# A change to a kernel

A Trainium2 kernel in raw Bass. Each change is traced through the code before it is run; then its result is given, and at the end why.

## The inputs

The reference program's inputs, by name, type and shape:

~~~text
L0_attn_a_inputs_q: float32 [8, 512, 256]
L0_attn_a_Wq: float32 [256, 256]
L0_attn_a_bq: float32 [256]
L0_attn_a_Wk: float32 [256, 256]
L0_attn_a_bk: float32 [256]
L0_attn_a_Wv: float32 [256, 256]
L0_attn_a_bv: float32 [256]
L0_attn_a_Wo: float32 [256, 256]
L0_attn_a_bo: float32 [256]
L0_attn_b_in_proj_w: float32 [1024, 256]
L0_attn_b_conv_w: float32 [512, 512, 4]
L0_attn_b_conv_b: float32 [512]
L0_attn_b_dt_w: float32 [512, 512]
L0_attn_b_dt_b: float32 [512]
L0_attn_b_A_log: float32 [512, 16]
L0_attn_b_D: float32 [512]
L0_attn_b_B_w: float32 [16, 512]
L0_attn_b_C_w: float32 [16, 512]
L0_attn_b_out_w: float32 [256, 512]
L0_ffn_Wr: float32 [256, 8]
L0_ffn_br: float32 [8]
L0_ffn_W1: float32 [8, 256, 512]
L0_ffn_b1: float32 [8, 512]
L0_ffn_W2: float32 [8, 512, 256]
L0_ffn_b2: float32 [8, 256]
~~~

## The kernel

This version passes the check below. Parts that the changes do not touch are left out, as marked.

~~~python
from contextlib import ExitStack
import concourse.bass as bass
from concourse import mybir
P = 128
BATCH, SEQ, D = 8, 512, 256
TOK = BATCH * SEQ
NCH = TOK // P
CPB = SEQ // P
KD = D // P
HEAD = 16
HPT = P // HEAD
E, HID = 8, 512
KH = HID // P
DI, NS, TAPS = 512, 16, 4
KI = DI // P
TILES = NCH + E - 1
TURNS = TILES // 2
# ... lines 18 to 23 stand in the diff
I32 = mybir.dt.int32
U32 = mybir.dt.uint32
# ... lines 26 to 28 left out
ds = bass.DynSlice
RC, RA, AHEAD = 2, 5, 3
# ... lines 31 to 64 stand in the diff
RING, WR = 4, 4
EARLY = 8
# ... lines 67 to 73 left out
Z_LAST, Y_LAST, OUT_LAST = (7, 4, 7, 4), (5, 0, 1, 7), (2, 3, 6, 4)
def h_buffers():
    free, use = [0.0] * 7, []
# ... lines 77 to 86 left out
V_TOK, V_PMAX, NV = 0, 1, 2
ROW = D + 2
# ... lines 89 to 98 left out
def build(nc, T):
    with ExitStack() as ctx:
        sems = {}
        def S(name):
            if name not in sems:
                sems[name] = ctx.enter_context(nc.semaphore(name))
            return sems[name]
# ... lines 106 to 110 left out
        mean, rstd, pmax = scales[:, :, 0], scales[:, :, 1], vals[:, :, V_PMAX]
        cst = sb("cst", [P, C_ALL])
        stats = sb("stats", [P, NCH, 6])
        nw = [sb(f"nw{i}", [P, NCH]) for i in range(4)]
# ... lines 115 to 118 left out
        tapw = sb("tapw", [P, TAPS, KD, DI])
# ... lines 120 to 124 left out
        mvec = sb("mvec", [P, 3, KI])
# ... lines 126 to 155 left out
        a_xt = s.take(KD * SEQ).rearrange("p (k t) -> p k t", k=KD)
        a_eq = s.take(KD * SEQ).rearrange("p (k t) -> p k t", k=KD)
        a_rq = s.take(KD * SEQ).rearrange("p (k t) -> p k t", k=KD)
        a_qf = s.take(KD * SEQ).rearrange("p (k t) -> p k t", k=KD)
# ... lines 160 to 165 left out
        a_ot = s.take(KD * SEQ).rearrange("p (k t) -> p k t", k=KD)
# ... lines 167 to 170 left out
        f_xt = [s.take(KD * SEQ).rearrange("p (k t) -> p k t", k=KD) for _ in range(2)]
# ... lines 172 to 196 left out
        u_raw = [s.take(KI * SEQ) for _ in range(2)]
        m_u = [u.rearrange("p (k t) -> p k t", k=KI) for u in u_raw]
        m_dt = [s.take(KI * SEQ).rearrange("p (k t) -> p k t", k=KI) for _ in range(2)]
        m_sz = s.take(KI * SEQ).rearrange("p (k t) -> p k t", k=KI)
        m_xt = [s.take(KD * (SEQ + PAD)).rearrange("p (k t) -> p k t", k=KD) for _ in range(2)]
        m_wt = [s.take(CPB * DI).rearrange("p (c d) -> p c d", c=CPB) for _ in range(2)]
        m_dbt = [s.take(CPB * DI).rearrange("p (c d) -> p c d", c=CPB) for _ in range(2)]
        m_a = [s.take(SEQ) for _ in range(RA)]
# ... lines 205 to 210 stand in the diff
        halves = [[w.rearrange("p c d -> p (c d)")[:, i * KD * SEQ:(i + 1) * KD * SEQ].rearrange("p (k t) -> p k t", k=KD)
# ... lines 212 to 217 stand in the diff
        ps = [ctx.enter_context(nc.psum_tensor(f"ps{i}", [P, 512], F32)) for i in range(8)]
        xs = [nc.dram_tensor(f"rows{r}", (TOK + 1, ROW), F32, kind="Internal").ap() for r in range(2)]
        c_rows = [nc.dram_tensor(f"c_rows{i}", (NS, SEQ), F32, kind="Internal").ap() for i in range(2)]
# ... lines 221 to 227 stand in the diff
            return 16 * (LINKS * (i // NS) + (i % NS - 2) // 2 + 1)
        def z_bank(b, o):
            return ps[(Z_LAST if b == BATCH - 1 else Z_BANK)[o]]
        def dt_bank(n, o):
            return ps[DT_BANK[o] if n else DT_FIRST[o]]
# ... lines 233 to 240 left out
        def _(sp):
# ... lines 242 to 251 left out
            sp.dma_start(mvec[:, :, :], T["mvec"]).then_inc(S("ld_m"), 16)
            def store_rows(r, b):
                at = kept(b) if r else b * CPB
                sp.dma_start(xs[r][b * SEQ:(b + 1) * SEQ, 0:D].rearrange("(c p) d -> p c d", p=P),
                             x[:, at:at + CPB, :]).then_inc(S(f"f{r}_rows"), 16)
            def scales_out(r):
                half = RING * SEQ
                sp.wait_ge(S("f_scales"), r + 1)
                for i in range(2):
                    lo = half * (i ^ r)
                    sp.dma_start(xs[r][lo:lo + half, D:ROW].rearrange("(c p) v -> p c v", p=P),
# ... lines 263 to 283 left out
            for k in range(TAPS - 1):
                send_tap(k)
            send_w1(0)
            send_tap(TAPS - 1)
            sp.wait_ge(S("f0_st0"), 16 * (TURNS + 1))
            sp.wait_ge(S("f0_st1"), 16 * TURNS)
            for b in range(BATCH):
                sp.dma_start(x[:, b * CPB:(b + 1) * CPB, :],
                             x_mid[b * SEQ:(b + 1) * SEQ].rearrange("(c p) d -> p c d", p=P))\
# ... lines 293 to 297 left out
            for b in range(BATCH):
                sp.wait_ge(S("m_cst"), 16 * (b + 1))
                for n in range(NS):
# ... lines 301 to 305 left out
                        store_c(b + 1)
# ... lines 307 to 320 stand in the diff
                    if b == BATCH - 1 and n == NS - 2:
# ... lines 322 to 327 stand in the diff
                            sp.wait_ge(S("m_y0"), KI * (BATCH - 1))
                        sp.dma_start(staged[k], xs[1][k * SEQ:(k + 1) * SEQ, 0:D].rearrange("(c p) d -> p c d", p=P))\
                            .then_inc(S(f"ld_back{k // 2}"), 16)
# ... lines 331 to 335 left out
            sp.wait_ge(S("f1_st0"), 16 * (TURNS + 1))
            sp.wait_ge(S("f1_st1"), 16 * TURNS)
        @block.gpsimd
        def _(g):
# ... lines 340 to 344 left out
            for r in range(2):
                g.dma_start(xs[r][TOK:TOK + 1], zero_row[0:1, :]).then_inc(S("row_zeroed"), 16)
            def a_bias(b):
                g.wait_ge(S("a_xn"), b + 1)
                xv = x[:, ds(CPB * b, CPB) if not isinstance(b, int) else slice(CPB * b, CPB * b + CPB), :]
                g.tensor_tensor(xv, xv, bo.unsqueeze(1).to_broadcast([P, CPB, D]), ALU.add).then_inc(S("a_bias"), 1)
# ... lines 351 to 354 left out
            def gather(r, j):
                g.indirect_dma_start(out=t_x[j % XB], out_offset=None, in_=xs[r],
                                     in_offset=bass.IndirectOffsetOnAxis(ap=idx[:, j:j + 1], axis=0))\
                    .then_inc(S(f"f_x{j % XB}"), 16)
            def send_tiles(r):
# ... lines 360 to 365 left out
                for j in range(TILES):
                    k, par = j // 2, j % 2
                    g.wait_ge(S(f"f{r}_y{par}"), k + 1)
                    g.indirect_dma_start(out=x_mid if r == 0 else T["out"].rearrange("b s d -> (b s) d"),
# ... lines 370 to 374 left out
            send_tiles(0)
# ... lines 376 to 391 stand in the diff
                g.wait_ge(S("m_scan"), KI * (i + 1))
                g.wait_ge(S(f"m_cl{i % RC}"), 16 * (i // RC + 1))
                g.tensor_tensor(h, h, m_c[i % RC].unsqueeze(1).to_broadcast([P, KI, SEQ]), ALU.mult)\
                    .then_inc(S("m_cp"), 1)
            def add_on(i):
                first = i - i % NS + i % 2
                g.wait_ge(S("m_cp"), i + 1)
                if i - 2 > first:
                    g.wait_ge(S(f"m_chain{i % 2}"), chained(i - 2))
                g.dma_start(m_h[H[first]], m_h[H[i]], accum_op=ALU.add).then_inc(S(f"m_chain{i % 2}"), 16)
            for i in range(BATCH * NS - 1):
                c_product(i)
                if i % NS in NORM_AFTER and i // NS < BATCH - 2:
                    for c in range(CPB):
                        if i % NS == NORM_AFTER[c]:
# ... lines 407 to 412 stand in the diff
            send_tiles(1)
        @block.scalar
        def _(a):
# ... lines 416 to 432 left out
            def attention(b, before, more):
# ... lines 434 to 436 left out
                for k in range(KD):
                    a.activation(a_eq[:, k, :], ps[2 + k][:, :], ACT.Exp, bias=bq[:, k:k + 1])
                    last = a.activation(a_rq[:, k, :], ps[2 + k][:, :], ACT.Relu, bias=bq[:, k:k + 1])
# ... lines 440 to 491 left out
            def tap_copy(n):
                a.wait_ge(S("tap_mm"), n + 1)
                a.activation(tapw[:, n // KD, n % KD, :], ps[n % 2][:, :], ACT.Copy).then_inc(S("tapw"), 1)
            def feed(r):
                a.wait_ge(S("f_lg"), 2 * r + 1)
                a.activation(r_ex, r_lg, ACT.Exp).then_inc(S("f_ex"), 1)
                if r == 0:
# ... lines 499 to 504 left out
                    a.activation(mvec[:, 1, :], mvec[:, 1, :], ACT.Copy, scale=0.5).then_inc(S("m_aexp"), 1)
# ... lines 506 to 511 left out
                def relu(e, par, n):
                    a.wait_ge(S(f"f{r}_ht{par}"), n + 1)
                    a.wait_ge(S(f"f{r}_ymm{par}"), n)
                    for k in range(KH):
                        last = a.activation(t_ht[par][:, k, :], ps[4 + par][:, k * P:(k + 1) * P], ACT.Relu,
                                            bias=b1t[:, row(e), k:k + 1].rearrange("p a b -> p (a b)"))
# ... lines 518 to 537 left out
            for n in range(4, KD * TAPS):
                tap_copy(n)
            def m_norm(n, c):
                if c == 0:
                    a.wait_ge(S("m_stat0"), min(n, 1) + 1)
# ... lines 543 to 566 stand in the diff
                    a.wait_ge(S("m_cst"), 16 * n)
                a.activation(m_bc[0:2 * NS, :], ps[BC_BANK][0:2 * NS, :], ACT.Copy).then_inc(S("m_bchi"), 1)
            def m_utevac(n, o):
                a.wait_ge(S("m_utr"), KI * n + o + 1)
                a.activation(m_wt[n % 2][:, :, o * P:(o + 1) * P],
                             ps[UT_BANK[o]][:, :].rearrange("p (c d) -> p c d", c=CPB), ACT.Copy)\
                    .then_inc(S("m_utc"), 1)
            def m_thevac(n, o):
                dt = dt_bank(n, o)[:, :]
                a.wait_ge(S("m_dmm"), KI * n + o + 1)
                a.activation(dt, dt, ACT.Tanh, bias=mvec[:, 1, o:o + 1], scale=0.5).then_inc(S("m_th"), 1)
# ... lines 578 to 580 left out
                    a.wait_ge(S("m_omm"), 2 * b)
                a.activation(m_sz[:, o, :], z_bank(b, o)[:, :], ACT.Tanh, scale=0.5).then_inc(S("m_zth"), 1)
# ... lines 583 to 594 stand in the diff
                b, n, k = g // SLOTS, g % SLOTS // KI, g % KI
                if n == 0:
# ... lines 597 to 601 left out
            def m_input(i, c):
                b, n = i // NS, i % NS
                if n == 0 and c == 0:
                    a.wait_ge(S("m_wt"), KI * (b + 1))
                    a.wait_ge(S("m_btc"), b + 1)
                if i >= 2:
                    a.wait_ge(S("m_tr"), KI * (i - 1))
                a.activation(m_dbt[i % 2][:, c, :], m_wt[b % 2][:, c, :], ACT.Copy, bias=1e-6,
# ... lines 610 to 616 stand in the diff
                    m_bchi(n)
                if q in TH_AT:
                    m_thevac(n, TH_AT.index(q))
                if n < BATCH - 1 and q in XTC_AT:
                    m_xtcopy(n + 1, XTC_AT.index(q))
            a.wait_ge(S("m_zero"), 2)
            a.wait_ge(S("m_stat0"), 1)
# ... lines 624 to 626 left out
            for k in range(KD):
                m_xtcopy(0, k)
# ... lines 629 to 635 stand in the diff
                m_thevac(0, o)
                if o == 2:
# ... lines 638 to 641 left out
            for c in range(XN):
# ... lines 643 to 645 left out
            for c in range(XN, CPB):
# ... lines 647 to 649 left out
            for b in range(BATCH):
                for q in range(SLOTS):
# ... lines 652 to 656 left out
                    if b and q in SKIP_AT:
                        m_skip(b - 1, SKIP_AT.index(q))
# ... lines 659 to 668 left out
                    if q in zth_at:
                        m_zevac(b, zth_at.index(q))
# ... lines 671 to 676 left out
        def _(v):
# ... lines 678 to 686 left out
            def layer_norm_scales(lo=0, hi=NCH, done=0):
                me, m2e, mo, m2o = [stats[:, lo:hi, i] for i in (1, 2, 4, 5)]
# ... lines 689 to 809 left out
            v.scalar_tensor_tensor(out=wr[:, :, :], in0=ps[0][:, 0:E].unsqueeze(1).to_broadcast([P, KD, E]), scalar=-1.0 / D,
                                   in1=wr[:, :, :], op0=ALU.mult, op1=ALU.add).then_inc(S("weights"), 1)
            a_normalise(BATCH - 1)
            a_update(BATCH - 1)
            def feed(r, updated, n_updated):
# ... lines 815 to 829 left out
                v.tensor_tensor(lg, lg, top, ALU.subtract).then_inc(S("f_lg"), 1)
                link(v.tensor_tensor(eq, eq, cst[:, C_DESC:C_DESC + E].unsqueeze(1).to_broadcast([P, NCH, E]), ALU.mult))
                link(v.tensor_reduce(r_m2, eq, AX.X, ALU.max))
                v.tensor_tensor(r_oh.rearrange("p (e c) -> p c e", e=E), eq, r_m2.unsqueeze(2).to_broadcast([P, NCH, E]), ALU.is_equal)\
# ... lines 834 to 841 left out
                link(v.tensor_tensor_scan(out=r_te, data0=ones[:, 0:E], data1=r_tl, initial=0.0,
                                          op0=ALU.mult, op1=ALU.add))
                v.tensor_scalar(r_tc, r_te, CEIL, None, ALU.add)
                link(v.scalar_tensor_tensor(out=total[:, :, 0], in0=r_te, scalar=-1.0, in1=r_tl, op0=ALU.add,
                                            op1=ALU.subtract))
                link(v.tensor_tensor_scan(out=r_cum, data0=cst[:, C_RST:C_RST + E * RUN], data1=ps[6][:, 0:E * RUN],
                                          initial=0.0, op0=ALU.mult, op1=ALU.add))
                v.wait_ge(S("by_ones"), 3 * r + 3)
                link(v.tensor_tensor(pm, rank, cum[:, :, 0:NCH], ALU.add))
                link(v.tensor_tensor(pm, pm, oh, ALU.mult))
# ... lines 852 to 854 left out
                v.scalar_tensor_tensor(out=r_pf, in0=r_hi, scalar=-CEIL, in1=r_pf, op0=ALU.add, op1=ALU.subtract)\
# ... lines 856 to 858 left out
                for i in range(NCH // GROUP):
# ... lines 860 to 862 left out
                    v.tensor_tensor(r_lo[i % 2], cst[:, C_LANE:C_LANE + P].unsqueeze(1).to_broadcast([P, GROUP, P]),
                                    r_pf[:, cs].unsqueeze(2).to_broadcast([P, GROUP, P]), ALU.is_equal)
                    link(v.tensor_tensor(r_h[i % 2], iota.unsqueeze(1).to_broadcast([P, GROUP, COLS]),
                                         r_hi[:, cs].unsqueeze(2).to_broadcast([P, GROUP, COLS]), ALU.is_equal))
                    v.tensor_tensor(r_val[i % 2], r_h[i % 2].unsqueeze(2).to_broadcast([P, GROUP, NV, COLS]),
                                    vals[:, cs, :].unsqueeze(3).to_broadcast([P, GROUP, NV, COLS]), ALU.mult)\
                        .then_inc(S("f_hot"), 1)
                c2 = r_cmp2.rearrange("p (j e) -> p j e", e=E)
                link(v.tensor_tensor(c2, iota.unsqueeze(2).to_broadcast([P, COLS, E]),
                                     r_tc.unsqueeze(1).to_broadcast([P, COLS, E]), ALU.is_ge))
# ... lines 873 to 878 left out
                def norm(k, par):
                    j = 2 * k + par
                    uses = r * ((TILES - j % XB + XB - 1) // XB) + j // XB + 1
                    v.wait_ge(S(f"f_x{j % XB}"), 16 * uses)
# ... lines 883 to 889 stand in the diff
                                     min_val=0, max_val=E - 1)
                    v.wait_ge(S(f"f{r}_ymm{par}"), k + 1)
# ... lines 892 to 901 stand in the diff
                norm(0, 0)
                norm(0, 1)
                for k in range(TURNS):
                    norm(k + 1, 0)
                    bias(k, 0)
                    if k < TURNS - 1:
                        norm(k + 1, 1)
                    result(k, 0)
                    bias(k, 1)
                    result(k, 1)
                bias(TURNS, 0)
                result(TURNS, 0)
            feed(0, "a_xupd", BATCH)
            v.wait_ge(S("ld_mid0"), 16)
            def m_stats(lo, hi):
                first_stats(lo, hi)
                v.scalar_tensor_tensor(out=nw[2][:, lo:hi], in0=mean[:, lo:hi], scalar=-1.0, in1=rstd[:, lo:hi],
                                       op0=ALU.mult, op1=ALU.mult).then_inc(S("m_stat0"), 1)
            m_stats(0, CPB)
            v.wait_ge(S("m_aexp"), 3)
            link(v.tensor_scalar(far[:, :], a_neg[:, :, :].rearrange("p k s -> p (k s)"), -2.5, None, ALU.is_lt))
# ... lines 923 to 928 stand in the diff
            def m_btcopy(n):
                v.wait_ge(S("m_btr"), n + 1)
                v.tensor_copy(m_bt[n % 2][:, :, :], ps[BT_BANK][:, :].rearrange("p (c j) -> p c j", c=CPB)[:, :, 0:NS])\
                    .then_inc(S("m_btc"), 1)
            def m_weigh(n, o):
                w = m_wt[n % 2][:, :, o * P:(o + 1) * P]
                v.wait_ge(S("m_dtr"), KI * n + o + 1)
                v.wait_ge(S("m_utc"), KI * n + o + 1)
                dt = (ps[DTT_BANK[o]] if n else dt_bank(n, o))[:, :].rearrange("p (c d) -> p c d", c=CPB)
                v.scalar_tensor_tensor(out=w, in0=dt, scalar=0.5, in1=w, op0=ALU.mult, op1=ALU.mult).then_inc(S("m_wt"), 1)
            def m_gate(b, o):
                v.wait_ge(S("m_zth"), KI * b + o + 1)
                v.scalar_tensor_tensor(out=m_sz[:, o, :], in0=m_sz[:, o, :], scalar=1.0,
                                       in1=z_bank(b, o)[:, :], op0=ALU.add, op1=ALU.mult).then_inc(S("m_sz"), 1)
            def m_add_even(b, k):
                v.wait_ge(S("m_chain0"), 16 * LINKS * (b + 1))
                v.wait_ge(S("m_y0"), KI * b + k + 1)
                y = ps[Y_BANK[k]][:, :]
                v.tensor_tensor(y, y, m_h[H[NS * b]][:, k, :], ALU.add).then_inc(S("m_add0"), 1)
            def m_add_odd(b, k):
                v.wait_ge(S("m_chain1"), 16 * LINKS * (b + 1))
                v.wait_ge(S("m_add0"), KI * b + k + 1)
                y = ps[Y_BANK[k]][:, :]
                v.tensor_tensor(y, y, m_h[H[NS * b + 1]][:, k, :], ALU.add).then_inc(S("m_add1"), 1)
            def m_final(b, k):
                v.wait_ge(S("m_add1"), KI * b + k + 1)
                v.wait_ge(S("m_sz"), KI * b + k + 1)
                v.scalar_tensor_tensor(out=m_sz[:, k, :], in0=ps[Y_BANK[k]][:, :], scalar=0.5, in1=m_sz[:, k, :],
                                       op0=ALU.mult, op1=ALU.mult).then_inc(S("m_y"), 1)
            def m_update(b, h, bank):
# ... lines 959 to 972 stand in the diff
                    m_btcopy(n)
                if q in WT_AT:
                    m_weigh(n, WT_AT.index(q))
            def m_scan(g, clip):
# ... lines 977 to 988 left out
                v.tensor_tensor_scan(out=h[:, k, :], data0=m_a[g % RA], data1=ps[SCAN_BANK[g % 3]][:, :],
                                     initial=0.0, op0=ALU.mult, op1=ALU.add).then_inc(S("m_scan"), 1)
            def m_last_product(k):
# ... lines 992 to 994 left out
                return v.tensor_tensor(h, h, c_end, ALU.mult)
# ... lines 996 to 999 left out
            def m_last_skip(k):
                v.wait_ge(S("m_ysum"), k + 1)
                v.scalar_tensor_tensor(out=ps[Y_LAST[k]][:, :], in0=m_u[(BATCH - 1) % 2][:, k, :], scalar=mvec[:, 2, k:k + 1],
                                       in1=ps[Y_LAST[k]][:, :], op0=ALU.mult, op1=ALU.add).then_inc(S("m_y0"), 1)
# ... lines 1004 to 1007 left out
            def m_last_final(k):
                v.wait_ge(S("m_add1"), KI * (BATCH - 1) + k + 1)
                v.wait_ge(S("m_sz"), KI * (BATCH - 1) + k + 1)
                v.scalar_tensor_tensor(out=m_sz[:, k, :], in0=ps[Y_LAST[k]][:, :], scalar=0.5, in1=m_sz[:, k, :],
                                       op0=ALU.mult, op1=ALU.mult).then_inc(S("m_y"), 1)
# ... lines 1013 to 1018 stand in the diff
                v.wait_ge(S("m_xupd"), 2 * (BATCH - 1) + c + 1)
                v.bn_stats(out=stats[:, place(BATCH - 1) + c, :], in_=x[:, kept(BATCH - 1) + c, :]).then_inc(S("m_stat"), 1)
            def m_close(b, q):
                for k in range(KI):
                    if q == ADD_AT[0][k]:
                        m_add_even(b, k)
                for k in range(KI):
                    if q == ADD_AT[1][k]:
                        m_add_odd(b, k)
                for k in range(KI):
                    if q == FINAL_AT[k]:
                        m_final(b, k)
            def m_all(clip):
                for b in range(BATCH):
                    for q in range(SLOTS):
# ... lines 1034 to 1038 left out
                        if b and q in UPDATE_AT:
                            m_update(b - 1, UPDATE_AT.index(q), OUT_BANK[UPDATE_AT.index(q)])
                        if b and q in STAT_AT:
                            m_stat(b - 1, STAT_AT.index(q))
                        gate_at = GATE_END if b == BATCH - 1 else GATE_AT
                        if q in gate_at:
                            m_gate(b, gate_at.index(q))
# ... lines 1046 to 1074 left out
        def _(t):
# ... lines 1076 to 1153 left out
            def x_turn(r, i):
                b = FEED_ORDER[r][i]
                if r == 0:
                    t.wait_ge(S("a_xadd"), b + 1)
# ... lines 1158 to 1165 stand in the diff
                        t.wait_ge(S("m_wt"), KI * BATCH)
                    elif i < IN_LAST:
                        t.wait_ge(S("f_raw"), BATCH + i)
                    else:
                        t.wait_ge(S("m_scan"), SLOTS * BATCH)
                for c in range(CPB):
# ... lines 1172 to 1178 stand in the diff
                t.wait_ge(S("f_xt"), BATCH * r + i + 1)
                for c in range(CPB):
# ... lines 1181 to 1202 left out
            def tap(k, d):
                t.wait_ge(S(f"ld_cw{k}"), 16 if k else 32)
                n = KD * k + d
                if n >= 2:
                    t.wait_ge(S("tapw"), n - 1)
# ... lines 1208 to 1214 left out
            def feed(r):
# ... lines 1216 to 1238 left out
                if r == 0:
# ... lines 1240 to 1246 stand in the diff
                        last = turned(ps[par][:, k * P:(k + 1) * P], t_n[par], k, 0)
# ... lines 1248 to 1251 left out
                def first(j, par, n):
# ... lines 1253 to 1273 left out
                first(0, 0, 0)
                for i in range(H):
                    even = expert(2 * i)
                    first(2 * i + 1, 1, i)
# ... lines 1278 to 1280 left out
                    first(2 * i + 2, 0, i + 1)
# ... lines 1282 to 1286 left out
            for n in range(4, KD * TAPS):
                tap(n // KD, n % KD)
            t.wait_ge(S("tapw"), TAPS * KD)
            def m_turn(n, c):
                t.wait_ge(S("m_xn"), CPB * n + c + 1)
                if n == 1 and c == 0:
                    t.wait_ge(S("m_utc"), KI)
                if n and c == 0:
                    t.wait_ge(S("m_btc"), n)
                if n >= 2 and c == 0:
                    t.wait_ge(S("m_wt"), KI * (n - 1) + 3)
# ... lines 1298 to 1316 stand in the diff
                for c in range(CPB):
                    last = t.transpose(ps[UT_BANK[o]][:, c * P:(c + 1) * P], m_u[n % 2][:, o, c * P:(c + 1) * P], ident)
                last.then_inc(S("m_utr"), 1)
# ... lines 1320 to 1328 stand in the diff
            def m_dtmm(n, o, k):
                if n == 0:
                    t.wait_ge(S("m_u"), k + 1)
                elif k == 0:
                    if o == 0:
                        t.wait_ge(S("m_u"), KI * (n + 1))
                    if o < 2:
                        t.wait_ge(S("m_utc"), KI * n + 3 + o)
                    if o >= 2:
                        t.wait_ge(S("m_wt"), KI * n + o - 1)
                mm = t.matmul(dt_bank(n, o)[:, :], dtw[:, k, o * P:(o + 1) * P], m_u[n % 2][:, k, :],
                              start=(k == 0), stop=(k == KI - 1))
                if k == KI - 1:
                    mm.then_inc(S("m_dmm"), 1)
            def m_bturn(n):
                t.wait_ge(S("m_bchi"), n + 1)
                for c in range(CPB):
                    last = t.transpose(ps[BT_BANK][:, c * P:c * P + 2 * NS], m_bc[0:2 * NS, c * P:(c + 1) * P],
                                       ident[0:2 * NS, 0:2 * NS])
                last.then_inc(S("m_btr"), 1)
            def m_dturn(n, o):
                t.wait_ge(S("m_dt1"), KI * n + o + 1)
                for c in range(CPB):
                    last = t.transpose((ps[DTT_BANK[o]] if n else dt_bank(n, o))[:, c * P:(c + 1) * P], m_dt[n % 2][:, o, c * P:(c + 1) * P], ident)
                last.then_inc(S("m_dtr"), 1)
            def m_zmm(b, o, k):
# ... lines 1355 to 1364 left out
                mm = t.matmul(z_bank(b, o)[:, :], zw[:, k, o * P:(o + 1) * P], m_xt[b % 2][:, k, PAD:],
                              start=(k == 0), stop=(k == KD - 1))
                if k == KD - 1:
                    mm.then_inc(S("m_zmm"), 1)
            def m_out(b, h, i):
                if i == 0:
                    t.wait_ge(S("m_y"), KI * (b + 1))
                    t.wait_ge(S("m_sz"), KI * (b + 1))
                c, k = 2 * h + i // KI, i % KI
                mm = t.matmul(ps[OUT_BANK[h]][:, (c % 2) * D:(c % 2) * D + D], m_sz[:, k, c * P:(c + 1) * P],
                              outw[:, k, :], start=(k == 0), stop=(k == KI - 1))
                if i == 2 * KI - 1:
                    mm.then_inc(S("m_omm"), 1)
            def m_spread(g):
# ... lines 1379 to 1384 left out
                    last = turned(ps[SCAN_BANK[g % 3]][:, c * P:(c + 1) * P], m_dbt[g // KI % 2][:, c, :], k, c)
# ... lines 1386 to 1392 stand in the diff
                        m_uturn(n, o)
                for k in range(KI):
                    if q == BC_AT[k]:
# ... lines 1396 to 1404 left out
                for c in range(CPB):
                    if n < BATCH - 1 and q == XT_AT[c]:
# ... lines 1407 to 1416 left out
            def y_sum(buffer, k, start, stop):
                mm = t.matmul(ps[Y_LAST[k]][:, :], ident, m_h[buffer][:, k, :], start=start, stop=stop)
                if stop:
                    mm.then_inc(S("m_ysum"), 1)
            first, end = NS * (BATCH - 1), NS * BATCH
            def m_sum(q):
# ... lines 1423 to 1431 left out
                for k in range(KI):
                    if q == SUM_AT[0][k]:
                        y_sum(H[first], k, True, False)
# ... lines 1435 to 1439 left out
            for c in range(CPB):
# ... lines 1441 to 1447 stand in the diff
            for o in range(2):
# ... lines 1449 to 1479 left out
            for k in range(KI):
                y_sum(H[first + 1], k, False, False)
# ... lines 1482 to 1485 left out
            for k in range(KI):
                t.wait_ge(S("m_y"), KI * (BATCH - 1) + k + 1)
                for c in range(CPB):
                    mm = t.matmul(ps[OUT_LAST[c]][:, 0:D], m_sz[:, k, c * P:(c + 1) * P], outw[:, k, :],
                                  start=(k == 0), stop=(k == KI - 1))
                    if k == KI - 1:
                        mm.then_inc(S("m_omm"), 1)
# ... lines 1493 to 1545 left out
~~~

## The check

Each version is built for the chip and then run in the instruction-level simulator with its race detector on. The run must end, and the outputs must be finite and agree with the reference within bounds. A version can fail by a data race, a semaphore race, a deadlock, NaN or inf, wrong values, a read of memory that it has not written, or a refusal by the build. The simulator fills memory that was never written with NaN and refuses most reads of bytes that still belong to an earlier tile.

## Change 1, to the kernel above

~~~diff
--- before.py
+++ after.py
@@ -18,6 +18,9 @@
 XB = 8
 XT = XB // 2
 PAD = TAPS - 1
+HALF = SEQ // 2
+TURN_OF = ((0, 0), (0, 1), (1, 1), (1, 0))
+PARTS = 3 * len(TURN_OF)
 LN_EPS, NORM_EPS = 1e-5, 1e-6
 F32 = mybir.dt.float32
 F32R = mybir.dt.float32r
@@ -31,34 +34,38 @@
 XN = 2
 SLOTS = NS * KI
 LINKS = NS // 2 - 1
-CONV_AT = ((0, 1, 2, 2, 3, 4, 5, 6), (7, 8, 8, 10, 11, 12, 13, 14), (14, 15, 16, 17, 18, 20, 21, 21), (22, 23, 24, 26, 28, 29, 30, 30))
-UT_AT = (12, 19, 25, 34)
+CONV_AT = ((0, 0, 1, 1, 2, 2, 3, 4, 4, 5, 5, 6), (7, 7, 8, 8, 9, 9, 10, 11, 11, 12, 12, 13), (14, 14, 15, 15, 16, 16, 17, 18, 18, 19, 19, 20), (21, 21, 22, 22, 23, 23, 24, 25, 25, 26, 26, 27))
+UT_AT = (11, 18, 25, 32)
 OUT_AT = ((23, 25, 25, 26, 28, 29, 32, 33), (38, 39, 41, 43, 43, 47, 49, 49))
-BC_AT = (19, 23, 27, 34)
+BC_AT = (31, 32, 32, 33)
 DT_AT = ((33, 34, 36, 36), (37, 38, 39, 40), (43, 44, 45, 47), (48, 49, 50, 51))
 DTT_AT = (40, 44, 50, 55)
 BT_AT = 41
 C_STORE = 10
+N_LOAD = 8
+JOIN_AT = (9, 16, 23, 30)
 Z_AT = ((52, 53), (54, 55), (56, 57), (58, 59))
-XT_AT = (52, 53, 55, 57)
-UC_AT = (10, 18, 25, 32)
-UTC_AT = (12, 21, 31, 36)
+XT_AT = (52, 53, 54, 56)
+UC_AT = (4, 11, 18, 25)
+UTC_AT = (13, 20, 27, 34)
 BCC_AT = 35
 TH_AT = (37, 41, 47, 52)
 ZTH_AT = (54, 56, 58, 60)
-NORM_AFTER = (9, 10, 11, 12)
-XTC_AT = (61, 63)
-ADD_AT = ((7, 8, 10, 15), (12, 14, 14, 17))
-FINAL_AT = (13, 15, 17, 21)
+NORM_AFTER = (9, 10, 11, 11)
+DIFFER_AFTER = 14
+XTC_AT = (58, 60)
+ADD_AT = ((7, 8, 14, 16), (11, 13, 15, 17))
+FINAL_AT = (12, 14, 16, 18)
 UPDATE_AT = (34, 50)
 STAT_AT = (36, 38, 58, 63)
-SKIP_AT = (3, 5, 8, 16)
+SKIP_AT = (3, 5, 13, 15)
 CLIP_AT = (38, 42, 48, 52)
 WT_AT = (40, 45, 51, 56)
 BTC_AT = 44
 GATE_AT = (55, 57, 59, 61)
-XT_BANK, CONV_BANK, UT_BANK, OUT_BANK = (0, 7), (0, 1, 0, 1), (0, 1, 0, 1), (4, 5)
-BC_BANK, BT_BANK, DT_BANK, DTT_BANK, Z_BANK, Y_BANK = 7, 7, (0, 1, 0, 1), (0, 1, 0, 1), (4, 5, 4, 5), (4, 5, 7, 4)
+XT_BANK, CONV_BANK, UT_BANK, OUT_BANK = (7, 0), (0, 1, 0, 1), (0, 1, 0, 1), (4, 5)
+BOTH_BANK = 7
+BC_BANK, BT_BANK, DT_BANK, DTT_BANK, Z_BANK, Y_BANK = 7, 7, (0, 1, 0, 1), (0, 1, 0, 1), (4, 5, 4, 5), (4, 5, 4, 5)
 SCAN_BANK = (2, 3, 6)
 DT_FIRST = (2, 3, 4, 5)
 AT_BANKS = ((6, 0, 3), (7, 3, 3), (1, 6, 2))
@@ -205,6 +212,8 @@
         m_h = [s.take(KI * SEQ).rearrange("p (k t) -> p k t", k=KI) for _ in range(5)]
         m_h += [x[:, c:c + 2 * CPB, :].rearrange("p c d -> p (c d)").rearrange("p (k t) -> p k t", k=KI)
                 for c in (RING * CPB, (RING + 2) * CPB)]
+        m_xd = x[:, CPB:2 * CPB, :].rearrange("p c d -> p (c d)").rearrange("p (s k t) -> p s k t", s=2, k=KD)
+        tap_sum = x[:, 2 * CPB:4 * CPB, :].rearrange("p c d -> p (c d)").rearrange("p (j k n) -> p j k n", j=2, k=KD)
         m_c = [s.take(SEQ) for _ in range(RC)]
         m_bc = s.take(SEQ)
         m_xn = m_bc.rearrange("p (c d) -> p c d", c=XN)
@@ -212,6 +221,7 @@
                    for i in range(2)] for w in (m_wt[0], m_dbt[0])]
         staged = [w[:, i * CPB * D:(i + 1) * CPB * D].rearrange("p (c d) -> p c d", c=CPB)
                   for w in (m_dt[0].rearrange("p k t -> p (k t)"), u_raw[0]) for i in range(2)]
+        staged += [tapw[:, k].rearrange("p d n -> p (d n)").rearrange("p (c d) -> p c d", c=CPB) for k in range(2)]
         x_turned = ([f_xt[i % 2] for i in range(BATCH)], [halves[i // IN_LAST][i % 2] for i in range(BATCH)])
         lg_raw = (r_pm, m_bc[:, 0:NCH * E])
         c_end = u_raw[0][:, 0:SEQ]
@@ -221,7 +231,13 @@
         x_mid = nc.dram_tensor("residual", (TOK, D), F32, kind="Internal").ap()
         block = ctx.enter_context(nc.Block())
         def kept(b):
-            return CPB * (b % RING)
+            return CPB if b == BATCH - 1 else 0
+        def conv_done(n, o):
+            return KI + 2 * (KI * (n - 1) + o + 1)
+        def tiles_done(r, par):
+            return r * (TURNS + 1 - par)
+        def rows_in(n):
+            return CPB if n else 0
         def place(b):
             return CPB * ((b + RING) % BATCH)
         def chained(i):
@@ -307,14 +323,28 @@
                     if n == NS - 3 and b:
                         sp.wait_ge(S("m_xupd"), 2 * b)
                         store_rows(1, b - 1)
-                    if n == 2 and 2 <= b < BATCH - 2:
-                        new = b + RING - 2
+                    if n == 2 and b >= 2:
                         sp.wait_ge(S("f1_rows"), 16 * (b - 1))
                         if b > 2:
-                            sp.wait_ge(S("ld_again"), 16 * (b - 2))
-                        sp.dma_start(x[:, kept(new):kept(new) + CPB, :],
-                                     x_mid[new * SEQ:(new + 1) * SEQ].rearrange("(c p) d -> p c d", p=P))\
-                            .then_inc(S("ld_again"), 16)
+                            sp.wait_ge(S("ld_late"), 16 * (b - 2))
+                        sp.dma_start(x[:, 0:CPB, :], x_mid[(b - 1) * SEQ:b * SEQ].rearrange("(c p) d -> p c d", p=P))\
+                            .then_inc(S("ld_late"), 16)
+                    if n == N_LOAD and b < BATCH - 2:
+                        sp.wait_ge(S("m_umm"), conv_done(b + 1, KI - 1))
+                        if b:
+                            sp.wait_ge(S("ld_rows"), 16 * b)
+                        sp.dma_start(x[:, CPB:2 * CPB, :],
+                                     x_mid[(b + 2) * SEQ:(b + 3) * SEQ].rearrange("(c p) d -> p c d", p=P))\
+                            .then_inc(S("ld_rows"), 16)
+                    if n == NS - 2 and b == BATCH - 2:
+                        sp.wait_ge(S("m_umm"), conv_done(BATCH - 1, KI - 1))
+                        sp.wait_ge(S("f1_rows"), 16 * (BATCH - 2))
+                        for k in range(RING, BATCH - 2):
+                            sp.dma_start(staged[k], xs[1][k * SEQ:(k + 1) * SEQ, 0:D].rearrange("(c p) d -> p c d", p=P))\
+                                .then_inc(S("ld_back0"), 16)
+                        sp.wait_ge(S("ld_rows"), 16 * (BATCH - 2))
+                        sp.dma_start(x[:, CPB:2 * CPB, :], x_mid[(BATCH - 1) * SEQ:BATCH * SEQ].rearrange("(c p) d -> p c d", p=P))\
+                            .then_inc(S("ld_rows"), 16)
                     if b == BATCH - 1 and n == NS - 4:
                         sp.wait_ge(S("f_tr"), BATCH + FEED_ORDER[1].index(2) + 1)
                         sp.dma_start(c_end, c_rows[b % 2][NS - 1].partition_broadcast(P)).then_inc(S("m_c_end"), 16)
@@ -322,6 +352,8 @@
                         break
                     if b == BATCH - 1 and n in BACK_AT:
                         k = BACK_AT.index(n)
+                        if k == 0:
+                            sp.wait_ge(S("ld_back0"), 32)
                         sp.wait_ge(S("f1_rows"), 16 * RING)
                         sp.wait_ge(S("m_exp"), SLOTS * (BATCH - 1))
                         if k >= 2:
@@ -376,16 +408,26 @@
             g.wait_ge(S("m_stat0"), 1)
             for xt in m_xt:
                 g.memset(xt[:, :, 0:PAD], 0.0).then_inc(S("m_zero"), 1)
+            g.wait_ge(S("m_stat0"), 2)
+            g.wait_ge(S("tapw"), TAPS * KD)
+            for j in range(2):
+                g.tensor_tensor(tap_sum[:, j], tapw[:, TAPS - 1 - 2 * j], tapw[:, TAPS - 2 - 2 * j], ALU.add)\
+                    .then_inc(S("m_zero"), 1)
+            def m_differ(n):
+                g.wait_ge(S("m_xtc"), KD * (n + 1))
+                for s in range(2):
+                    g.tensor_tensor(m_xd[:, s], m_xt[n % 2][:, :, PAD + 1 - 2 * s:PAD + SEQ - 2 * s:2],
+                                    m_xt[n % 2][:, :, PAD:PAD + SEQ - 1:2], ALU.subtract).then_inc(S("m_xd"), 1)
+            m_differ(1)
             def m_norm(n, c):
                 if c == 0:
                     g.wait_ge(S("m_cst"), 16 * n)
                     g.wait_ge(S("m_btr"), n)
-                    if n >= RING:
-                        g.wait_ge(S("ld_again"), 16 * (n - RING + 1))
+                    g.wait_ge(S("ld_rows"), 16 * (n - 1))
                 if c >= XN:
                     g.wait_ge(S("m_xct"), CPB * n + c - XN + 1)
                 i = CPB * n + c
-                g.tensor_scalar(m_xn[:, c % XN, :], x[:, kept(n) + c, :], rstd[:, i:i + 1], nw[2][:, i:i + 1],
+                g.tensor_scalar(m_xn[:, c % XN, :], x[:, rows_in(n) + c, :], rstd[:, i:i + 1], nw[2][:, i:i + 1],
                                 ALU.mult, ALU.add).then_inc(S("m_xn"), 1)
             def c_product(i):
                 h = m_h[H[i]]
@@ -407,6 +449,8 @@
                             m_norm(i // NS + 2, c)
                 if i % NS >= 2 and i < BATCH * NS - 4:
                     add_on(i)
+                if i % NS == DIFFER_AFTER and i // NS < BATCH - 2:
+                    m_differ(i // NS + 2)
             for lo, at in ((0, RING * CPB), (RING * CPB, 0)):
                 g.tensor_copy(vals[:, lo:lo + RING * CPB, V_TOK], cst[:, C_TOK + at:C_TOK + at + RING * CPB])\
                     .then_inc(S("tok"), 1)
@@ -543,24 +587,26 @@
                     if n:
                         a.wait_ge(S("m_cst"), 16 * n)
                         a.wait_ge(S("m_btr"), n)
-                    if n >= RING:
-                        a.wait_ge(S("ld_again"), 16 * (n - RING + 1))
                 if c >= XN:
                     a.wait_ge(S("m_xct"), CPB * n + c - XN + 1)
                 i = CPB * n + c
-                a.activation(m_xn[:, c % XN, :], x[:, kept(n) + c, :], ACT.Identity, bias=nw[2][:, i:i + 1],
+                a.activation(m_xn[:, c % XN, :], x[:, rows_in(n) + c, :], ACT.Identity, bias=nw[2][:, i:i + 1],
                              scale=rstd[:, i:i + 1]).then_inc(S("m_xn"), 1)
             def m_xtcopy(n, k):
                 a.wait_ge(S("m_xct"), CPB * (n + 1))
                 if n >= 2 and k == 0:
                     a.wait_ge(S("m_zmm"), KI * (n - 1))
                 a.activation(m_xt[n % 2][:, k, PAD:], ps[XT_BANK[k]][:, :], ACT.Copy).then_inc(S("m_xtc"), 1)
-            def m_uevac(n, o):
-                a.wait_ge(S("m_umm"), KI * n + o + 1)
+            def m_uevac(o):
+                a.wait_ge(S("m_umm"), o + 1)
+                a.activation(m_u[0][:, o, :], ps[CONV_BANK[o]][:, :], ACT.Identity, bias=mvec[:, 0, o:o + 1])\
+                    .then_inc(S("m_u"), 1)
+            def m_both(n, o):
+                a.wait_ge(S("m_umm"), conv_done(n, o) - 1)
                 if n >= 2:
                     a.wait_ge(S("m_y0"), KI * (n - 2) + o + 1)
-                a.activation(m_u[n % 2][:, o, :], ps[CONV_BANK[o]][:, :], ACT.Identity, bias=mvec[:, 0, o:o + 1])\
-                    .then_inc(S("m_u"), 1)
+                a.activation(m_u[n % 2][:, o, 1::2], ps[BOTH_BANK][:, o % 2 * HALF:(o % 2 + 1) * HALF], ACT.Identity,
+                             bias=mvec[:, 0, o:o + 1]).then_inc(S("m_both"), 1)
             def m_bchi(n):
                 a.wait_ge(S("m_bcmm"), n + 1)
                 if n:
@@ -583,12 +629,8 @@
             def m_skip(b, k):
                 if k < 2:
                     a.wait_ge(S("m_sz"), KI * (b + 1))
-                if k == 2:
-                    a.wait_ge(S("m_xtc"), KD * min(b + 3, BATCH))
-                    if b == 0:
-                        a.wait_ge(S("m_btc"), 2)
-                if k == 3:
-                    a.wait_ge(S("m_y"), KI * b + 1)
+                else:
+                    a.wait_ge(S("m_y"), KI * b + k - 1)
                 a.activation(ps[Y_BANK[k]][:, :], m_u[b % 2][:, k, :], ACT.Copy, scale=mvec[:, 2, k:k + 1])\
                     .then_inc(S("m_y0"), 1)
             def m_decay(g):
@@ -610,7 +652,7 @@
                              scale=m_bt[b % 2][:, c, n:n + 1]).then_inc(S("m_dbt"), 1)
             def m_pre(n, q):
                 if q in UC_AT:
-                    m_uevac(n, UC_AT.index(q))
+                    m_both(n, UC_AT.index(q))
                 if q in UTC_AT:
                     m_utevac(n, UTC_AT.index(q))
                 if q == BCC_AT:
@@ -629,7 +671,7 @@
             for o in range(KI):
                 if o:
                     m_utevac(0, o - 1)
-                m_uevac(0, o)
+                m_uevac(o)
             m_utevac(0, KI - 1)
             m_bchi(0)
             for o in range(KI):
@@ -883,7 +925,7 @@
                     if k:
                         v.wait_ge(S(f"f{r}_tr{par}"), k)
                     v.tensor_scalar(t_n[par], t_x[j % XB][:, 0:D], t_x[j % XB][:, D:D + 1], t_x[j % XB][:, D + 1:ROW],
-                                    ALU.subtract, ALU.mult).then_inc(S(f"f{r}_n{par}"), 1)
+                                    ALU.subtract, ALU.mult).then_inc(S(f"f_n{par}"), 1)
                 def bias(k, par):
                     j = 2 * k + par
                     e = v.value_load(tile_e[0:1, ds(j, 1)] if not isinstance(j, int) else tile_e[0:1, j:j + 1],
@@ -892,10 +934,10 @@
                     if not (isinstance(k, int) and k == 0):
                         v.wait_ge(S(f"f{r}_st{par}"), 16 * k)
                     v.tensor_tensor(t_y[par], ps[6 + par][:, 0:D], b2[:, row(e), :].rearrange("p a d -> p (a d)"), ALU.add)\
-                        .then_inc(S(f"f{r}_yb{par}"), 1)
+                        .then_inc(S(f"f_yb{par}"), 1)
                 def result(k, par):
                     j = 2 * k + par
-                    v.wait_ge(S(f"f{r}_yb{par}"), k + 1)
+                    v.wait_ge(S(f"f_yb{par}"), tiles_done(r, par) + k + 1)
                     v.scalar_tensor_tensor(out=t_y[par], in0=t_y[par], scalar=tabs[:, j:j + 1],
                                            in1=t_x[j % XB][:, 0:D], op0=ALU.mult, op1=ALU.add).then_inc(S(f"f{r}_y{par}"), 1)
                 v.wait_ge(S(f"ld_ffn{r}"), LD_FFN)
@@ -923,6 +965,12 @@
             v.tensor_reduce(far_sum[:, :], far[:, :], AX.X, ALU.add).then_inc(S("weights"), 1)
             v.wait_ge(S("by_ones"), 4)
             link(v.tensor_copy(far_flag[:, :], ps[6][:, 0:1]))
+            def m_join(n, o):
+                v.wait_ge(S("m_both"), KI * (n - 1) + o + 1)
+                v.wait_ge(S("m_umm"), conv_done(n, o))
+                u = m_u[n % 2][:, o, :].rearrange("p (t s) -> p t s", s=2)
+                v.tensor_tensor(u, ps[CONV_BANK[o]][:, :].rearrange("p (s t) -> p t s", s=2),
+                                u[:, :, 1].unsqueeze(2).to_broadcast([P, HALF, 2]), ALU.add).then_inc(S("m_u"), 1)
             def m_clip(n, o):
                 v.wait_ge(S("m_th"), KI * n + o + 1)
                 v.tensor_scalar(m_dt[n % 2][:, o, :], dt_bank(n, o)[:, :], 1.0, 2e-4, ALU.add, ALU.max).then_inc(S("m_dt1"), 1)
@@ -959,14 +1007,16 @@
                 v.wait_ge(S("m_omm"), 2 * b + h + 1)
                 c = kept(b) + 2 * h
                 xv = x[:, c:c + 2, :]
-                if b >= RING:
-                    v.wait_ge(S("ld_again"), 16 * (b - RING + 1))
+                if b:
+                    v.wait_ge(S("ld_late"), 16 * b)
                 v.tensor_tensor(xv, ps[bank][:, :].rearrange("p (c d) -> p c d", c=2), xv, ALU.add)\
                     .then_inc(S("m_xupd"), 1)
             def m_stat(b, c):
                 v.wait_ge(S("m_xupd"), 2 * b + c // 2 + 1)
                 v.bn_stats(out=stats[:, place(b) + c, :], in_=x[:, kept(b) + c, :]).then_inc(S("m_stat"), 1)
             def m_pre(n, q):
+                if n and q in JOIN_AT:
+                    m_join(n, JOIN_AT.index(q))
                 if q in CLIP_AT:
                     m_clip(n, CLIP_AT.index(q))
                 if q == BTC_AT:
@@ -1013,6 +1063,7 @@
             def m_last_update(c):
                 done = 2 * (BATCH - 1) + c + 1
                 v.wait_ge(S("m_omm"), done)
+                v.wait_ge(S("ld_rows"), 16 * (BATCH - 1))
                 xv = x[:, kept(BATCH - 1) + c, :]
                 v.tensor_tensor(xv, ps[OUT_LAST[c]][:, 0:D], xv, ALU.add).then_inc(S("m_xupd"), 1)
             def m_last_stat(c):
@@ -1158,8 +1209,8 @@
                     if i >= 3:
                         t.wait_ge(S("f_raw"), i - 2)
                 else:
-                    if b < RING:
-                        t.wait_ge(S(f"ld_back{b // 2}"), 32)
+                    if b < BATCH - 2:
+                        t.wait_ge(S(f"ld_back{b // 2 % 2}"), 64 if b < 2 else 32)
                     else:
                         t.wait_ge(S("m_xupd"), 2 * b + 1 if b == BATCH - 1 else 2 * (b + 1))
                     if i == 0:
@@ -1172,7 +1223,7 @@
                     if r and b == BATCH - 1 and c:
                         t.wait_ge(S("m_xupd"), 2 * b + c + 1)
                     for k in range(KD):
-                        rows = staged[b][:, c, :] if r and b < RING else x[:, (kept(b) if r else CPB * b) + c, :]
+                        rows = staged[b][:, c, :] if r and b < BATCH - 2 else x[:, (kept(b) if r else CPB * b) + c, :]
                         last = turned(ps[FEED_PAIR[r][i][k]][:, c * P:(c + 1) * P], rows, k, c)
                 last.then_inc(S("f_tr"), 1)
             def logits(r, i):
@@ -1240,7 +1291,7 @@
                     tap(1, 1)
                     t.wait_ge(S("tapw"), KD * 2)
                 def tr(par, n):
-                    t.wait_ge(S(f"f{r}_n{par}"), n + 1)
+                    t.wait_ge(S(f"f_n{par}"), tiles_done(r, par) + n + 1)
                     if not (isinstance(n, int) and n == 0):
                         t.wait_ge(S(f"f{r}_xt{par}"), n)
                     for k in range(KD):
@@ -1298,19 +1349,42 @@
                 for k in range(KD):
                     last = turned(ps[XT_BANK[k]][:, c * P:(c + 1) * P], m_xn[:, c % XN, :], k, c)
                 last.then_inc(S("m_xct"), 1)
+            def m_conv_first(o, i):
+                if o == 0 and i == 0:
+                    t.wait_ge(S("m_xtc"), KD)
+                if o >= 2 and i == 0:
+                    t.wait_ge(S("m_utc"), o - 1)
+                d, k = i // TAPS, i % TAPS
+                mm = t.matmul(ps[CONV_BANK[o]][:, :], tapw[:, k, d, o * P:(o + 1) * P], m_xt[0][:, d, k:k + SEQ],
+                              start=(i == 0), stop=(i == TAPS * KD - 1))
+                if i == TAPS * KD - 1:
+                    mm.then_inc(S("m_umm"), 1)
             def m_conv(n, o, i):
+                part, (d, j) = i // len(TURN_OF), TURN_OF[i % len(TURN_OF)]
+                first, last = i % len(TURN_OF) == 0, (i + 1) % len(TURN_OF) == 0
                 if o == 0 and i == 0:
+                    t.wait_ge(S("m_zero"), 4)
                     t.wait_ge(S("m_xtc"), KD * n + 1)
-                if o == 0 and i == TAPS:
+                if o == 0 and i == 2:
                     t.wait_ge(S("m_xtc"), KD * n + 2)
+                if o == 0 and part and first:
+                    t.wait_ge(S("m_xd"), 2 * (n - 1) + part)
                 if o == 1 and i == 0 and n >= 2:
                     t.wait_ge(S("m_wt"), KI * n)
-                if o >= 2 and i == 0:
+                if o and i == 0:
+                    t.wait_ge(S("m_both"), KI * (n - 1) + o)
+                if o >= 2 and part == 1 and first:
                     t.wait_ge(S("m_utc"), KI * n + o - 1)
-                d, k = i // TAPS, i % TAPS
-                mm = t.matmul(ps[CONV_BANK[o]][:, :], tapw[:, k, d, o * P:(o + 1) * P], m_xt[n % 2][:, d, k:k + SEQ],
-                              start=(i == 0), stop=(i == TAPS * KD - 1))
-                if i == TAPS * KD - 1:
+                if part == 0:
+                    out, lo = ps[BOTH_BANK], o % 2 * HALF
+                    w = tap_sum[:, j, d, o * P:(o + 1) * P]
+                    mm = t.matmul(out[:, lo:lo + HALF], w, m_xt[n % 2][:, d, PAD - 2 * j:PAD - 2 * j + SEQ - 1:2],
+                                  start=first, stop=last)
+                else:
+                    out, lo = ps[CONV_BANK[o]], (2 - part) * HALF
+                    w = tapw[:, TAPS - part - 2 * j, d, o * P:(o + 1) * P]
+                    mm = t.matmul(out[:, lo + j:lo + HALF], w, m_xd[:, part - 1, d, 0:HALF - j], start=first, stop=last)
+                if i == PARTS - 1 or i == len(TURN_OF) - 1:
                     mm.then_inc(S("m_umm"), 1)
             def m_uturn(n, o):
                 t.wait_ge(S("m_u"), KI * n + o + 1)
@@ -1320,9 +1394,7 @@
             def m_bcmm(n, k):
                 if k == 0:
                     t.wait_ge(S("m_xtc"), KD * (n + 1))
-                if k == 0 and n >= 2:
-                    t.wait_ge(S("m_y"), KI * (n - 2) + 3)
-                t.wait_ge(S("m_u"), KI * n + k + 1)
+                t.wait_ge(S("m_u"), KI * (n + 1) if n else k + 1)
                 mm = t.matmul(ps[BC_BANK][0:2 * NS, :], bcw[:, k, :], m_u[n % 2][:, k, :], start=(k == 0), stop=(k == KI - 1))
                 if k == KI - 1:
                     mm.then_inc(S("m_bcmm"), 1)
@@ -1386,7 +1458,7 @@
                 last.then_inc(S("m_tr"), 1)
             def m_prep(n, q):
                 for o in range(KI):
-                    for i in range(TAPS * KD):
+                    for i in range(PARTS):
                         if q == CONV_AT[o][i]:
                             m_conv(n, o, i)
                     if q == UT_AT[o]:
@@ -1441,7 +1513,7 @@
                 m_turn(0, c)
             for o in range(KI):
                 for i in range(TAPS * KD):
-                    m_conv(0, o, i)
+                    m_conv_first(o, i)
                     if o and i == TAPS:
                         m_uturn(0, o - 1)
                         m_bcmm(0, o - 1)
~~~

### Trace

1. Hunks in order.
- Constants: HALF=256, TURN_OF, PARTS=12; new slot tables; N_LOAD=8, JOIN_AT, DIFFER_AFTER=14; XT_BANK (7,0), BOTH_BANK=7, Y_BANK (4,5,4,5).
- Views: m_xd over x chunks 4..7, tap_sum over chunks 8..15, staged[4..5] over tapw[:,0..1].
- kept (0, or 4 for the last batch), conv_done, tiles_done, rows_in.
- SP: ld_late loads into chunks 0..3, ld_rows loads into chunks 4..7, staged[4..5] loads on ld_back0, one ld_back0 wait.
- GpSimd: tap_sum, m_differ (m_xd); m_norm waits on ld_rows.
- ScalarE: m_uevac for batch 0 only, m_both (bank 7), new m_skip waits.
- VectorE: f_n, f_yb shared by both rounds; m_join; ld_late and ld_rows waits.
- TensorE: x_turn waits, tr wait, m_conv_first, three-part m_conv, m_bcmm wait.

2. Shapes. m_xd is 4·256=1024 = 2·KD·256 floats. tap_sum is 2048 = 2·2·512. staged[4] is KD·DI=1024 = CPB·D. `PAD+1:PAD+SEQ:2` is 4..514, 256 elements; s=1 gives 2..512; `PAD:PAD+SEQ-1:2` gives 3..513. All lie inside 515. GpSimd touches SBUF only; m_join has one PSUM input. No SBUF is added.

3. Arithmetic. Let w0..w3 be the taps, xe[t]=x[2t], xo[t]=x[2t+1]. Part 0 gives (w3+w2)xe[t]+(w1+w0)xe[t-1]. Part 1 adds w3(xo[t]-xe[t]) + w1(xo[t-1]-xe[t-1]). The sum is w3 xo[t]+w2 xe[t]+w1 xo[t-1]+w0 xe[t-1], the odd output. Part 2 uses d1[t]=xo[t-1]-xe[t] with w2, w0, giving w3 xe[t]+w2 xo[t-1]+w1 xe[t-1]+w0 xo[t-2], the even output. The dropped column at t=0 for j=1 is zero by padding. Part 1 sits at lo=256 (s=1, odd) and part 2 at lo=0, matching `p (s t) -> p t s`. The arithmetic holds.

4. Accumulation bits. Parts 1 and 2 share a bank but run in sequence. The Trainium skill, PSUM — Partial Sum Buffer, says a starting matmul clears bits, not data, so part 1's finished sum survives part 2's start. Each group starts with j=0 at full width, so the j=1 writes add.

5. Counts. m_umm: 4 from batch 0, then 2 per o (i=3, i=11). conv_done(1,0)=6, and m_both waits 5, the part-0 increment. m_zero reaches 4. m_xd: `2*(n-1)+part` gives 1, 2 for n=1 and 13, 14 for n=7; m_differ runs for n=1 and b+2=2..7, total 14. Two back-to-back GpSimd increments are met in order on the same partitions. f_n: norm runs 20 times for par 0 and 19 for par 1 (TILES=39, TURNS=19), equal to tiles_done(1,par). f_yb agrees.

6. Chunks 4..7 carry rows and m_xd in turn. Is batch 1's data overwritten by m_differ(1) early? It waits `m_xtc ≥ 8/2`, that is KD·2=4, after transposes of all normalised rows of batch 1. It also follows `m_stat0 ≥ 2`, so the statistics have read those rows. The load at n=8 of batch b waits conv_done(b+1,3), so every m_xd read is done. m_norm(b+2) waits 16(b+1). m_differ(b+2) waits m_xtc, which follows the norms. The final load waits conv_done(7,3) and 96; m_last_update waits 112. The chain closes.

7. tap_sum overwrites chunks 8..15 (batches 2, 3) after m_stat0≥2. That the second m_stats call covers those chunks is in lines left out; `nw[2]` being indexed for all batches afterwards is consistent with it. No printed reader of those chunks remains, since rows_in and kept give only 0 and 4.

8. Chunks 0..3. The ld_late load at n=2 of batch b≥2 waits f1_rows 16(b-1), the store of batch b-2 issued at n=13 of batch b-1. m_update(b-1) waits 16(b-1), and loads run b=2..7, reaching 96 for m_update(6). Is the bn_stats read ordered before the load? m_stat(b-2,c) at slots 36, 38, 58, 63 of batch b-1 reads chunks 0..3 on VectorE. The store waits only `m_xupd ≥ 2b`, which covers the update at slot 50, not the stats at 58 and 63. Before the change, ld_again at the same place loaded kept(b+2)=kept(b-2) under the same waits, so the exposure is not new. The order must come from the per-n SP lines: the m_c ring (RC=2) can be reloaded only after c_product, which waits `m_scan ≥ KI*(i+1)`. By n=2 of batch b that implies scans of batch b, later on VectorE than slot 63. The wait itself is left out.

9. Bank 7 through a batch: m_both groups at slots 0..22, bcmm 31..33, bturn 41, m_turn 52..56. Part 0 for o≥1 waits m_both of o-1. For o=0 it waits `m_xtc ≥ KD*n+1`, the copy out of XT_BANK[0]=7. bcmm waits `m_u ≥ KI*(n+1)`, joins that follow m_both. m_turn waits m_btc. Bank 0: part 1 for o=0 follows m_xtc 2n+2 at i=2, bank 1 follows m_wt KI·n. For n=1, o=1, bank 1 was last read by m_utevac(0,3), and m_turn(1,0) waits `m_utc ≥ KI`. For o≥2 the m_utc wait closes it. m_turn on bank 0 follows m_weigh(n-1,2) by `KI*(n-1)+3`.

10. Y banks. m_skip k=2 waits m_y KI·b+1 (final 0, bank 4, slot 12 before 13); k=3 waits +2 (slot 14 before 15). Consistent.

11. Cycles. m_both(n,o) at slots 4, 11, 18, 25 waits m_y0 of skips at 3, 5, 13, 15, all earlier on ScalarE. Joins at 9, 16, 23, 30 precede uturns at 11, 18, 25, 32. utevac at 13, 20 precedes part 1 of o=2, 3 at 16, 23. bcmm at 31 follows join 30. The SP load at slot about 32 follows conv end 27; norms after i=9..11 precede m_turn at 52..56. m_xtcopy at 58, 60 precedes m_differ after state 14 (scans to slot 59). c_product(15) then needs scans only, and ScalarE slot 60 needs nothing from it. The m_xtcopy wait on m_zmm KI(n-1) for target b+2 refers to batch b, computed at slots 52..59 of batch b if m_zmm is run for b there: 59 > 58. m_xtcopy(b+2,0) at ScalarE slot 58 waits `m_zmm ≥ KI*(b+1)`, the matmul at TensorE slot 59. z banks are read by gates in batch b (GATE_AT 55..61), so this is batch b. TensorE slot 59 needs, before it, m_spread for slot 58 or 58+AHEAD, fed by m_input from ScalarE, and m_zmm(3) needs bank 5 freed by gate(1) at VectorE slot 57. The spread waits on m_dbt, issued ahead by ScalarE, and a scan three slots back, which needs m_decay on ScalarE. With spread running ahead up to g+3=61, it needs scan 58, hence decay 58. The position of m_decay relative to m_pre within slot 58, and any lead, is in lines left out. Previously slot 61 exceeded 59, so the move reverses the printed order.

12. ld_back0: two loads reach 32, SP waits 32, two more reach 64; x_turn waits 64 for b<2 and 32 for b=4, 5. Since the wait precedes the later loads, 32 is unambiguous. tapw is overwritten after conv_done(7,3).

13. Weighing. No printed line shows a certain fault. The open point is step 11: a wait at ScalarE slot 58 on TensorE slot 59, a deadlock only if unseen look-ahead needs later ScalarE work; three scan banks and RA=5 give slack. The riskiest new access is the reuse of chunks 4..7, closed by `sp.wait_ge(S("m_umm"), conv_done(b + 1, KI - 1))`. The forecast is a pass, with deadlock the likeliest alternative.

Verdict before the run: it passes the check (chance of passing: 62 in 100).

### Result

The version passed the check.

## Why change 1 passed

A near version failed with a data race:

~~~text
PsumBankConflict: PSUM bank conflict (core 0): PE WRITE(ps7) and the earlier Activation READ(ps7) both use PSUM bank 7, partitions 0-31, and nothing orders them: the earlier instruction is Activation instruction #356 and engine PE is only synchronized with Activation instructions through #353.
Prior Instruction I-3552 : ACT Activation wait:S[m_umm]>=5 out=[dt.float32@arena_set+2049:[[34850, 128], [2, 256]]] in=[dt.float32@ps7_set:[[512, 128], [1, 256]], dt.float32@mvec_set:[[12, 128], [1, 1]], 1, 0] func=ActivationFunctionType.Identity  update:S[m_both]++1
[cut]
~~~

From that version to this one:

~~~diff
--- before.py
+++ after.py
@@ -1372,5 +1372,7 @@
                 if o == 1 and i == 0 and n >= 2:
                     t.wait_ge(S("m_wt"), KI * n)
-                if o >= 2 and i == 0:
+                if o and i == 0:
+                    t.wait_ge(S("m_both"), KI * (n - 1) + o)
+                if o >= 2 and part == 1 and first:
                     t.wait_ge(S("m_utc"), KI * n + o - 1)
                 if part == 0:
~~~

PSUM bank 7 is where the near version broke. Part 0 of `m_conv(n, o)` writes half `o % 2` of `ps[BOTH_BANK]`, and `m_both` reads that half on ScalarE. Consecutive o use different columns but the same bank and partitions. The Trainium skill, PSUM — Partial Sum Buffer, gives the rule: two engines on one bank and quadrant collide even at different addresses, so the guard must be by bank.

The protecting line is `if o and i == 0: t.wait_ge(S("m_both"), KI * (n - 1) + o)`. For n=1, o=1 it waits for 1, the increment of `m_both(1, 0)`.

The near version lacked it and had no wait on that read at o=1. The message names I-3552, which reads 256 columns of ps7 with `m_umm>=5`. That is `conv_done(1, 0) - 1` = 6 - 1, so it is `m_both(1, 0)`. The PE write is cut from the message; it is likely part 0 of `m_conv(1, 1, 0)` into columns 256..511.

The same hunk moves the `m_utc` wait to part 1. That is safe because `m_utc` guards `CONV_BANK[o]`, which part 1 writes first. By the skill page the unguarded pair can raise `PSUM_COLLISION` on a chip (not run).

The trace in hindsight. One claim in step 11 is false: `c_product(15)` does not need scans only, since it also waits on `m_cl{i % RC}` for its `m_c` load. The slip did not affect the result. Step 9 decided it: "Part 0 for o≥1 waits m_both of o-1" is the line the near version lacked, though the step did not state that disjoint halves of one bank still conflict. Step 13 ranked the reuse of chunks 4..7 and a deadlock above bank 7.

Some steps rested on left-out lines, among them step 7 (what the second `m_stats` call covers), step 8 (the order of `m_stat` at slots 58 and 63 before the `ld_late` load, also leaning on the earlier code) and step 11 (a guessed look-ahead of `m_spread`). The run settles these for the simulator: no deadlock from `XTC_AT = (58, 60)` and no race on chunks 0..3 or 8..15. It settles nothing about the chip.

To carry over. When a change packs alternating matmul outputs into halves of one PSUM bank, check that each group's first matmul waits for the other engine's read of the previous half, since disjoint columns in one bank and quadrant still collide.
